# A change to a kernel

A Trainium2 kernel in raw Bass. Each change is traced through the code before it is run; then its result is given, and at the end why.

## The inputs

From the reference program:

~~~python
kernel_name = 'mk_perceiver_d2_seqx_r2_e4c3b0'
~~~

The reference program's inputs, by name, type and shape:

~~~text
x: float32 [1, 512, 512]
ctx_1024: float32 [1, 8192, 512]
mask_BxS2_bk0: bool [1, 8192]
mask_Bx1xSxS2_ik1: int32 [1, 1, 512, 8192]
L0_xattn_Wq: float32 [512, 512]
L0_xattn_bq: float32 [512]
L0_xattn_Wkv: float32 [1024, 512]
L0_xattn_bkv: float32 [1024]
L0_xattn_qn_w: float32 [32]
L0_xattn_qn_b: float32 [32]
L0_xattn_kn_w: float32 [32]
L0_xattn_kn_b: float32 [32]
L0_xattn_Wo: float32 [512, 512]
L0_xattn_bo: float32 [512]
L0_attn_w_qkv: float32 [512, 1536]
L0_attn_b_qkv: float32 [1536]
L0_attn_w_out: float32 [512, 512]
L0_attn_b_out: float32 [512]
L0_ffn_router: float32 [512, 8]
L0_ffn_W1: float32 [8, 512, 2048]
L0_ffn_W2: float32 [8, 2048, 512]
L1_xattn_Wq: float32 [512, 512]
L1_xattn_bq: float32 [512]
L1_xattn_Wk: float32 [512, 512]
L1_xattn_bk: float32 [512]
L1_xattn_Wv: float32 [512, 512]
L1_xattn_bv: float32 [512]
L1_xattn_Wo: float32 [512, 512]
L1_xattn_bo: float32 [512]
L1_attn_cantor_coords: float32 [1024]
L1_attn_Wq: float32 [512, 512]
L1_attn_Wk: float32 [512, 512]
L1_attn_Wv: float32 [512, 512]
L1_attn_Wo: float32 [512, 512]
L1_attn_bo: float32 [512]
L1_ffn_Wg: float32 [512, 8]
L1_ffn_W1: float32 [8, 512, 1024]
L1_ffn_W2: float32 [8, 1024, 512]
~~~

## The kernel

This version passes the check below. Parts that the changes do not touch are left out, as marked.

~~~python
import numpy as np
import concourse.bass as bass
from concourse import mybir
F32 = mybir.dt.float32
F32R = mybir.dt.float32r
BF16 = mybir.dt.bfloat16
I32 = mybir.dt.int32
U8 = mybir.dt.uint8
U32 = mybir.dt.uint32
ALU = mybir.AluOpType
ACT = mybir.ActivationFunctionType
AX = mybir.AxisListType
S, D, H, HD = 512, 512, 16, 32
# ... lines 14 to 20 stand in the diff
SCALE = float(np.float32(1.0) / np.sqrt(np.float32(32.0)))
class Tok:
    def __init__(self, nc, name, to):
        self.sem, self.name, self.to = nc.alloc_semaphore(name), name, to
class Queue:
    def __init__(self, name):
        self.name, self.items, self.stack = name, [], []
    def __call__(self, fn, tok=None, n=1):
        self.items.append(("op", fn, tok, n))
    def take(self, tok, n=1):
        assert tok.to == self.name, (tok.name, tok.to, self.name)
        self.items.append(("take", tok, n))
    def reach(self, tok, n):
        assert tok.to == self.name, (tok.name, tok.to, self.name)
        self.items.append(("reach", tok, n))
    def give(self, tok, n=1):
        self.items.append(("give", tok, n))
    def load(self, reg, src, lo, hi):
        self.items.append(("load", reg, src, lo, hi))
# ... lines 40 to 77 left out
    def add(name, x, dt=F32):
# ... lines 79 to 124 left out
def build(nc, a, out, stop=99, dbg=None):
    q = {n: Queue(n) for n in ("pe", "act", "dve", "pool", "sp")}
    pe, act, dve, pool, sp = (q[n] for n in ("pe", "act", "dve", "pool", "sp"))
    toks = {}
    def T(name, to):
        if name not in toks:
            toks[name] = Tok(nc, name, to)
        assert toks[name].to == to, name
        return toks[name]
    base = (nc.sbuf_base + 31) // 32 * 32
    def sb(name, shape, dt, at):
        size = int(np.prod(shape[1:])) * {F32: 4, F32R: 4, I32: 4, BF16: 2, U8: 1}[dt]
        assert at % 32 == 0 and base + at + size <= nc.sbuf_usable_end, (name, at, size)
        return nc.alloc_sbuf_tensor_at(name, shape, dt, offset=base + at)
    ps = nc.alloc_psum_tensor("ps", [128, 8, 512], F32)
    CARR, COFF = constants()
    CW, CA, CB = CARR.shape[1], COFF["og"][0], COFF["bk"][0]
    QST, KST, VT, RAW, CH, CL = 0, 32768, 65536, 73728, 81920, 90112
    PP, RR, AO, WK, WV, HL = 98304, 114688, 122880, 131072, 147456, 163840
    KC, SQ, STD, RSH, CON = 176128, 184320, 192512, 194560, 196608
    qst = sb("qst", [128, H, 512], F32R, QST)
    kst = sb("kst", [128, H, 512], F32R, KST)
    vt = sb("vt", [128, CHT, 512], F32, VT)
    raw = sb("raw", [128, CHT, 4, KT], F32, RAW)
    ch = sb("ch", [128, CHT, 4, KT], F32R, CH)
    cl = sb("cl", [128, CHT, 4, KT], F32R, CL)
    pp = sb("pp", [128, 8, 512], F32, PP)
    rr = sb("rr", [128, 4, 512], F32, RR)
# ... lines 153 to 163 left out
    xs = sb("xs", [128, 4, 512], F32, RR)
    bo = sb("bo", [128, 512], F32, HL + 8192)
    wqh = sb("wqh", [128, 4, 512], F32R, KST)
    y0 = sb("y0", [128, 4, 512], F32, KST + 8192)
    wq0 = sb("wq0", [128, 4, 512], F32, AO)
    wk0 = sb("wk0", [128, 4, 512], F32, KST + 24576)
    wv0 = sb("wv0", [128, 4, 512], F32, VT)
    wql = sb("wql", [128, 4, 512], F32R, AO)
    yth = sb("yth", [128, 4, 512], F32R, PP)
    ytl = sb("ytl", [128, 4, 512], F32R, PP + 8192)
    hp = sb("hp", [128, 2, 3, 512], F32R, PP)
    y1 = sb("y1", [128, 4, 512], F32, AO)
    chr_ = sb("chr", [128, 4, 512], F32, CH)
    wv1h, wv1l = (sb(n, [128, 4, 512], F32R, o) for n, o in (("wv1h", KC), ("wv1l", SQ)))
    tq = sb("tq", [128, 4, 512], F32, PP)
# ... lines 179 to 182 left out
    C = {k: conr[:, o - CB:o - CB + w] if dt == F32R else con[:, o:o + w * (2 if dt == BF16 else 4) // 4].bitcast(dt)
# ... lines 184 to 186 left out
    def sm(name, n, dt=F32, parts=128):
        nonlocal at
        if name not in small:
            small[name] = sb(name, [parts, n], dt, at)
            at += (n * 4 + 31) // 32 * 32
        return small[name]
    mrow = nc.dram_tensor("mrow", (67, KT), F32).ap()
    ends = nc.dram_tensor("ends_in", (2, S), F32).ap()
    often = nc.dram_tensor("often_in", (4, S), F32).ap()
    fr = {b: T("fr%d" % b, "pe") for b in range(8)}
    def load(dst, src, tok):
        sp(lambda e, R: e.dma_start(dst, src), tok, 16)
    m32 = sm("m32", 32, I32)[0:NT, :]
    m8 = m32.bitcast(U8)
    bcol = sm("bcol", 32)
    bcol1 = sm("bcol1", 12)
# ... lines 203 to 220 left out
    dchain = T("dchain", "dve")
    def chain(fn, tok=dchain):
        dve(fn, tok)
        if tok is dchain:
            dve.take(dchain)
# ... lines 226 to 228 left out
    def want(f):
        act(lambda e, R: e.activation(hot[:], C["one"], f), achain)
        act.take(achain)
# ... lines 232 to 267 left out
    def tell_all():
        for n in ("pe", "act", "dve", "pool", "sp"):
            dve.give(T("l_n_" + n, n))
# ... lines 271 to 277 left out
    def split_high(src, hi, ready, n):
        if ready is not None:
            act.take(ready, n)
        act(lambda e, R: e.activation(hi, src, ACT.Copy), T("w_hi", "dve"))
    def split_low(src, hi, lo, tok):
        dve.take(T("w_hi", "dve"))
        dve(lambda e, R: e.tensor_tensor(lo, src, hi.bitcast(F32), ALU.subtract), tok)
# ... lines 285 to 290 left out
    class Norm:
        def __init__(self, y, yh, yl, banks):
            self.y, self.yh, self.yl, self.banks = y, yh, yl, banks
            self.st, self.mv, self.sd, self.rs = sm("ln_st", 24), sm("ln_mv", 8), sm("ln_sd", 4), sm("ln_rs", 4)
        def stats(self, t):
            st, mv = self.st[:, 6 * t:6 * t + 6], self.mv[:, 2 * t:2 * t + 2]
            chain(lambda e, R: e.bn_stats(st, xs[:, t, :]))
            dve(lambda e, R: e.bn_aggr(mv, st), T("ln_v", "act"))
            act.take(T("ln_v", "act"))
            act(lambda e, R: e.activation(self.sd[:, t:t + 1], self.mv[:, 2 * t + 1:2 * t + 2], ACT.Sqrt, bias=eps5[:, 0:1]), T("ln_s", "dve"))
        def scaled(self, t):
            rs = self.rs[:, t:t + 1]
            dve.take(T("ln_s", "dve"))
            chain(lambda e, R: e.reciprocal(rs, self.sd[:, t:t + 1]))
            dve(lambda e, R: e.tensor_scalar(self.y[:, t, :], xs[:, t, :], self.mv[:, 2 * t:2 * t + 1], rs, ALU.subtract, ALU.mult), T("ln_y", "pe"))
        def turn(self, t):
            b = self.banks[t]
            pe.take(T("ln_y", "pe"))
            pe.take(fr[b])
            for c in range(4):
                pe(lambda e, R, c=c: e.transpose(ps[:, b, 128 * c:128 * c + 128], self.y[:, t, 128 * c:128 * c + 128], C["ident"]),
                   T("ln_t", "act") if c == 3 else None)
            act.take(T("ln_t", "act"))
            act(lambda e, R: e.activation(self.yh[:, :, 128 * t:128 * t + 128], ps[:, b, :].rearrange("p (c t) -> p c t", c=4), ACT.Copy),
                T("ln_rdy", "pe") if self.yl is None else T("ln_h", "dve"))
        def low(self, t):
            if self.yl is not None:
                dve.take(T("ln_h", "dve"))
                dve(lambda e, R: e.tensor_tensor(self.yl[:, :, 128 * t:128 * t + 128], ps[:, self.banks[t], :].rearrange("p (c t) -> p c t", c=4),
                                                 self.yh[:, :, 128 * t:128 * t + 128].bitcast(F32), ALU.subtract), T("ln_rdy", "pe"))
        def taken(self, t):
            pe.take(T("ln_rdy", "pe"))
            pe.give(fr[self.banks[t]])
    def product(o, wh, wl, xh, xl, tok, part=None):
# ... lines 325 to 327 left out
        for c, k in ops if part is None else ops[part * half:(part + 1) * half]:
            w, x = ((wh[c], xh[c]), (wl[c], xh[c]), (wh[c], xl[c]))[k]
            first, last = (c, k) == ops[0], (c, k) == ops[-1]
# ... lines 331 to 333 left out
    class Heads:
        def __init__(self, wh, wl, xh, xl, bias, norm, dst, is_q, mask=False, slot=None, kept=None):
# ... lines 336 to 341 left out
        def products(self, g, b, part=None):
# ... lines 343 to 347 left out
        def products_by_row(self, c, banks, ready):
            pe.take(ready)
            for g in range(4):
# ... lines 351 to 353 left out
                wh, wl = (w[:, c, 128 * g:128 * g + 128] for w in (self.wh, self.wl))
# ... lines 355 to 362 left out
        def drain(self, g, b):
            bias = self.bias[:, g:g + 1]
# ... lines 365 to 372 left out
        def low(self, g, b):
            if not self.norm:
                s, bias = self.slot(g), self.bias[:, g:g + 1]
# ... lines 376 to 380 left out
        def project(self, g, b, part=None):
# ... lines 382 to 410 left out
        def scale(self, g, b):
# ... lines 412 to 493 left out
    def values(k, b, part=None):
        if part in (None, 0):
# ... lines 496 to 539 left out
    def attend(before, after, mask=None):
# ... lines 541 to 558 left out
        def pv(s):
# ... lines 560 to 562 left out
            for j in range(4):
                tok = T("s_ps", "dve") if t == 3 else T("vt_free", "act") if g == 3 else None
                pe(lambda e, R, j=j: e.matmul(ps[32 * j:32 * j + 32, 4 + g % 2, :], vt[:, t, 128 * g + 32 * j:128 * g + 32 * j + 32],
                                              pp[:, 4 * (s % 2) + j, :], start=(t == 0), stop=(t == 3), skip_group_check=True), tok if j == 3 else None)
        def adds(s):
            t = s % 4
            if t == 1:
                dve.take(T("rr_free", "dve"))
            for u in range(4):
                x = pp[:, 4 * (s % 2) + u, :]
                dve.take(T("p_rdy", "dve"))
                if t == 1:
                    y = pp[:, 4 * (1 - s % 2) + u, :]
                    dve(lambda e, R, u=u, x=x, y=y: e.tensor_tensor(rr[:, u, :], x, y, ALU.add), T("pa_free", "act"))
                elif t:
                    dve(lambda e, R, u=u, x=x: e.tensor_tensor(rr[:, u, :], rr[:, u, :], x, ALU.add), T("pa", "dve"))
                    if u:
                        dve.take(T("pa", "dve"))
                        dve.give(T("pa_free", "act"))
            if t >= 2:
                dve.take(T("pa", "dve"))
                dve.give(T("pa_free", "act"))
                if t == 3:
                    dve.give(T("r_rdy", "pe"))
# ... lines 587 to 619 left out
    def sums(g, rr=rr):
        pe.take(T("r_rdy", "pe"))
        for j in range(4):
            pe(lambda e, R, j=j: e.matmul(ps[32 * j:32 * j + 32, 6, :], C["og"][:, 32 * g:32 * g + 32], rr[:, j, :], start=False, stop=False,
                                          skip_group_check=True), T("rr_free", "dve") if j == 3 else None)
    zb = sm("zb", 128)[:].bitcast(BF16)
# ... lines 626 to 629 left out
    yrows = nc.dram_tensor("yrows", (S * 2 + 256, D), F32).ap()
    xrows = nc.dram_tensor("xrows", (S * 2 + 256, D), F32).ap()
    pool(lambda e, R: e.memset(zb, 0.0), T("zb_p", "pool"))
    for w in (rsh, rsl):
        pool(lambda e, R, w=w: e.memset(w[:].bitcast(F32), 0.0), T("zb_p", "pool"))
    pool.take(T("zb_p", "pool"), 3)
    pool.give(T("pool_dve", "dve"))
    def center_and_split(w, of, also):
        for c in range(5):
# ... lines 639 to 644 left out
            if c:
                src, hi, lo, tok = of(c - 1)
                split_low(src, hi, lo, T(tok, "pe"))
    def start0(norm, hq):
# ... lines 649 to 709 left out
        for g in range(4):
            hq.drain(g, g)
# ... lines 712 to 714 left out
        dve.take(T("pool_dve", "dve"))
    def start1(norm):
        sp.take(T("xs_rdy", "sp"))
        sp(lambda e, R: e.dma_start(xsave, xs[:].rearrange("p t n -> p (t n)")), T("xsave", "sp"), 16)
# ... lines 719 to 723 left out
    def xattn(L, norm):
        p = "L%d_xattn_" % L
        if L == 0:
            act.give(T("raw_free", "sp"))
# ... lines 728 to 734 left out
            bias, bv = bcc, bcol[:, 8:12]
            qn, kn = (bcol[:, 12:13], bcol[:, 13:14]), (bcol[:, 14:15], bcol[:, 15:16])
        else:
            bias, bv, qn, kn = bcol1, bcol1[:, 8:12], None, None
        KB, VB = (7, 4, 5, 6), (7, 4, 7, 5)
        hq = Heads(wqh, wql, [yth[:, c, :] for c in range(4)], [ytl[:, c, :] for c in range(4)], bias[:, 0:4], qn, qst, True, kept=rr,
                   slot=(lambda g: g) if qn else None)
        hk = chunk_heads(bias[:, 4:8], kn)
        hk.slot = (lambda g: g) if kn else lambda g: (g + 2) % 4
        hk.done = T("key_rdy", "pe")
        if L == 0:
            start0(norm, hq)
# ... lines 747 to 751 left out
        row_of(qst[96:97], 66, 1)
        sp.take(T("q1", "sp"), 16)
        if kn:
            hk.products_by_row(0, KB, T("wk_rdy", "pe"))
            hq.deviation(0, False)
            hk.products_by_row(1, KB, T("wk_rdy", "pe"))
            hq.invert()
            for g in range(4):
                hq.scale(g, g)
            for c in range(2, 4):
                hk.products_by_row(c, KB, T("wk_rdy", "pe"))
            for g in range(4):
                hq.scaled(g, g)
                hq.part_high(g)
                if g:
                    hq.part_low(g - 1)
# ... lines 768 to 824 left out
        zero(rr, "rr_p")
        pool.give(T("r_rdy", "pe"))
        pool.give(T("pool_dve", "dve"))
# ... lines 828 to 846 left out
            pool.give(T("kc_free", "act"))
        dve.take(T("pool_dve", "dve"))
        pe.take(T("ones_rdy", "pe"))
        zero_sums()
        if L == 0:
            for k in range(16):
                pool(lambda e, R, k=k: e.dma_start((xrows, yrows)[k // 8][1024 + k % 8 * 32:1056 + k % 8 * 32, :].rearrange("p (b n) -> (p b) n", b=4), zb.bitcast(F32)), T("zr", "pool"), 16)
        hk.slot, hk.done = lambda g: g % 2, T("kst_rdy", "pe")
        for n in q:
            q[n].begin("loop", "nl", "i")
        load_chunk(lambda R: R["i"] + 2)
        load_mask(lambda R: R["i"] + 1)
# ... lines 859 to 866 left out
        def before(s):
# ... lines 868 to 877 left out
            if s in rbs:
                hk.scale(rbs[s], 5)
        def after(s):
# ... lines 881 to 889 left out
            last = {1: 3, 15: 0, 16: 1}.get(s)
# ... lines 891 to 906 left out
        def high(s):
            w, k, h, l, ld, tok = coming[s]
            split_high(w[:, k], h[:, k], ld if k == 0 else None, 16)
        def lower(s):
            w, k, h, l, ld, tok = coming[s]
            split_low(w[:, k], h[:, k], l[:, k], T(tok, "pe") if k == 3 else None)
        def first(s):
# ... lines 914 to 953 left out
        norm = Norm(y1, yth, ytl, (1, 2, 3, 6))
# ... lines 955 to 957 left out
    cnt, uni = sm("cnt", 64), sm("uni", 1)
# ... lines 959 to 969 left out
            pool(lambda e, R, c=c, d=d: e.tensor_scalar(d[:], msk[c % 2][:], 1, None, ALU.is_equal), T("ms", "pool"))
# ... lines 971 to 974 left out
                pool(lambda e, R: e.tensor_tensor(macc[:], macc[:], meq[:], ALU.add), T("ms", "pool"))
# ... lines 976 to 979 left out
            pool(lambda e, R, w=w: e.tensor_tensor(macc[:, 0:w], macc[:, 0:w], macc[:, w:2 * w], ALU.add), T("ms", "pool"))
            pool.take(T("ms", "pool"))
        pool(lambda e, R: e.tensor_tensor(cnt[:], macc[:, 0:64], macc[:, 64:128], ALU.add), T("ms_rdy", "dve"))
    def seen_keys():
        kt, k64, a64, u = sm("kt", 64), sm("keep0", 128), sm("act0", 1), sm("un", 64)
        dve.take(T("ms_rdy", "dve"))
        dve(lambda e, R: e.tensor_scalar(kt[:], cnt[:], 0.0, None, ALU.is_equal), dchain)
        dve(lambda e, R: e.tensor_scalar(u[:], cnt[:], float(S), None, ALU.is_equal), dchain)
        dve.take(dchain, 2)
        chain(lambda e, R: e.tensor_tensor(u[:], u[:], kt[:], ALU.add))
        chain(lambda e, R: e.tensor_reduce(uni[:], u[:], AX.X, ALU.min))
        dve.give(T("dve_pe", "pe"))
        pe.take(T("dve_pe", "pe"))
        pe.take(fr[7])
        pe(lambda e, R: e.transpose(ps[0:64, 7, 0:128], kt[:], C["ident"]), T("pe_dve", "dve"))
        dve.take(T("pe_dve", "dve"))
        chain(lambda e, R: e.tensor_copy(k64[0:NT, :], ps[0:64, 7, 0:128]))
        dve.give(fr[7])
        chain(lambda e, R: e.tensor_reduce(a64[0:NT, :], k64[0:NT, :], AX.X, ALU.max))
        list_rank(k64[0:NT, :], a64[0:NT, :])
        list_place(a64[0:NT, :])
        list_out()
# ... lines 1002 to 1203 left out
            pool(lambda e, R, t=t: e.tensor_tensor(xs[:, t, :], xs[:, t, :], bo[:], ALU.add), T("xb", "dve"))
# ... lines 1205 to 1237 left out
    def sattn(L, norm):
        yh, yl = ([w[:, c, :] for c in range(4)] for w in (yth, ytl))
        if L == 0:
            bias = bcol[:, 16:28]
# ... lines 1242 to 1246 left out
        else:
            bias = C["z12"]
# ... lines 1249 to 1252 left out
        hq = Heads(wvh, wvl, yh, yl, bias[:, 0:4], None, qst, True, slot=lambda g: 0)
# ... lines 1254 to 1363 left out
        def pv(s):
# ... lines 1365 to 1367 left out
            first, last = s % 4 == 0, s % 4 == 3
# ... lines 1369 to 1377 left out
        def adds(s):
            g, t = s // 4, order[s % 4]
            q0, w = queries_of(t)
            x, y = P[s % 3][:, :, 0:w], kc[:, :, q0:q0 + w]
            dve.take(T("p_rdy", "dve"))
            if g < 3:
                if s % 4 == 0 and g:
                    dve.take(T("rr_free", "dve"))
                if t in fresh:
                    dve(lambda e, R: e.tensor_copy(y, x), T("pa", "dve"))
                else:
                    dve(lambda e, R: e.tensor_tensor(y, y, x, ALU.add), T("pa", "dve"))
                dve.take(T("pa", "dve"))
                dve.give(T("pb_free", "act"))
                if s % 4 == 3:
                    dve.give(T("r_rdy", "pe"))
            else:
                for j in range(4):
                    pe(lambda e, R, j=j: e.matmul(ps[32 * j:32 * j + 32, 6, q0:q0 + w], C["og"][:, 32 * g:32 * g + 32], P[s % 3][:, j, 0:w],
                                                  start=False, stop=False, skip_group_check=True), T("s_ps", "dve") if s == 15 and j == 3 else None)
            if s % 4 == 3:
                dve.take(T("s_ps", "dve"))
                if g == 3:
                    dve.give(T("vt_free", "act"), 4)
                    dve.give(T("qk_done", "sp"))
                dve(lambda e, R: e.tensor_copy(ao[:, g, :], ps[:, 4 + g % 2, :]), fr[4 + g % 2])
        for s in range(17):
# ... lines 1405 to 1412 left out
            if s:
                pv(s - 1)
                adds(s - 1)
# ... lines 1416 to 1423 left out
        if L == 0:
            dve.give(T("rx_rdy", "pool"))
# ... lines 1426 to 1428 left out
        norm = Norm(y1, yt, None, (1, 2, 3, 6))
        finish(bias[:, 8:12], flat(ch), flat(cl), [wvh[:, g] for g in range(4)], [wvl[:, g] for g in range(4)], kc, 1, norm)
        dve.give(T("raw_free", "sp"))
        return norm
    ring = sb("ring", [128, 8, 4, 4, 128], F32, QST)
    yt = sb("yt", [128, 4, 512], F32, PP)
    ht = sb("ht", [128, 16, 256], F32, KC)
    xg = sb("xg", [128, 2, 512], F32, PP + 8192)
    xgt = sb("xgt", [128, 4, 256], F32, PP + 12288)
    yet = sb("yet", [128, 4, 256], F32, CH)
# ... lines 1439 to 1445 stand in the diff
        if "r_" + name not in small:
            small["r_" + name] = sb("r_" + name, [128, n], dt, ratt[0])
            ratt[0] += (n * 4 + 31) // 32 * 32
            assert ratt[0] <= RAW + 8192
        return small["r_" + name]
# ... lines 1451 to 1457 stand in the diff
            for c in range(4):
                pe(lambda e, R, c=c: e.matmul(ps[:, 4, 8 * t:8 * t + 8], yt[:, c, 128 * t:128 * t + 128], wr[:, 32 * L + 8 * c:32 * L + 8 * c + 8],
                                              start=c == 0, stop=c == 3),
                   T("pe_dve", "dve") if t == 3 and c == 3 else None)
        def parts(t):
            split(y1[:, t, :], y1h[:, t, :], y1l[:, t, :], None, 0, None)
# ... lines 1464 to 1476 left out
        chain(lambda e, R: e.tensor_copy(lg[:], ps[:, 4, 0:32]))
        dve.give(fr[4])
        gt = rs("gt", 256)
        S4 = [128, 4, 8, 8]
        v4 = gt[:].rearrange("p (t e f) -> p t e f", t=4, e=8)
# ... lines 1482 to 1497 stand in the diff
        for t in range(3):
            pe(lambda e, R, t=t: e.matmul(ps[:, 5, 8 * t + 8:32], C["onesb"],
                                          selb[:, 8 * t:8 * t + 8].rearrange("p (b e) -> p b e", b=1).broadcast_to([128, 3 - t, 8]),
                                          start=False, stop=t == 2, skip_group_check=True))
        for t in range(4):
            pe(lambda e, R, t=t: e.matmul(ps[:, 5, 32:40], C["onesb"], selb[:, 8 * t:8 * t + 8], start=t == 0, stop=t == 3, skip_group_check=True),
               T("pe_dve", "dve") if t == 3 else None)
        dve.take(T("pe_dve", "dve"))
        rx, gw, li = sm("rx", 8, I32), sm("gw", 8), sm("li", LW, I32)
        cnt = ps[:, 5, 32:40]
        p0, pf, first, lower, tx, fx = rs("p0", 32), rs("pf", 4), rs("first", 8), rs("lower", 64), rs("tx", 64), rs("fx", 8)
# ... lines 1509 to 1521 stand in the diff
        dve(lambda e, R: e.tensor_copy(rx[:], fx[:]), T("rx_rdy", "pool"))
        if L == 0:
            pool.reach(T("zr", "pool"), 256)
        pool.take(T("rx_rdy", "pool"))
        for k in range(2):
            for t in range(4):
                pool(lambda e, R, k=k, t=t: e.indirect_dma_start(xrows, bass.IndirectOffsetOnAxis(ap=rx[:, 4 * k + t:4 * k + t + 1].bitcast(U32), axis=0),
# ... lines 1529 to 1591 stand in the diff
        W = a["L%d_W" % L]
        rx, gw, li = sm("rx", 8, I32), sm("gw", 8), sm("li", LW, I32)
        if L == 0:
            pool.take(T("rx_rdy", "pool"))
            scan_mask(0)
        UN = ["u%d" % u for u in range(2 * NU)]
        def weights(row, u):
            sp(lambda e, R: e.dma_start(ring[:, u].rearrange("p f c n -> p (f c n)"), W[bass.ds(row(R) + u, 1)].rearrange("a p n -> (a p) n")),
               T("w_" + UN[u], "pe"), 16)
        sp.take(T("qk_done", "sp"))
        for u in range(2 * NU):
# ... lines 1603 to 1615 stand in the diff
        def turn_in():
            pe.take(T("xg_rdy", "pe"), 16)
            for t in range(2):
                pe.take(fr[6 + t])
                for c in range(4):
                    pe(lambda e, R, t=t, c=c: e.transpose(ps[:, 6 + t, 128 * c:128 * c + 128], xg[:, t, 128 * c:128 * c + 128], C["ident"]),
                       T("t_ps", "dve") if c == 3 else None)
        def turn_in_out():
            for t in range(2):
                dve.take(T("t_ps", "dve"))
                dve(lambda e, R, t=t: e.tensor_copy(xgt[:, :, 128 * t:128 * t + 128], ps[:, 6 + t, :].rearrange("p (c n) -> p c n", c=4)), fr[6 + t])
            dve.give(T("xg_free", "sp"))
        def turn_out():
            for b in range(4):
                pe.take(fr[b])
            for t in range(2):
                pe.take(fr[6 + t])
                for c in range(4):
                    pe(lambda e, R, t=t, c=c: e.transpose(ps[:, 6 + t, 128 * c:128 * c + 128], yet[:, c, 128 * t:128 * t + 128], C["ident"]),
                       T("t_ps", "dve") if c == 3 else None)
        def turn_out_out():
            dve.take(T("y_free", "dve"), 16)
            for t in range(2):
                dve.take(T("t_ps", "dve"))
# ... lines 1640 to 1643 left out
        def put_rows(at, done):
            sp.load("yr", at, 0, 2 * S)
            sp.take(T("ye_rdy", "sp"))
            sp(lambda e, R: e.dma_start(yrows[bass.ds(R["yr"], 256), :].rearrange("(t p) n -> p t n", p=128), ye[:]), done, 16)
        def item(N):
            if L == 0:
                want(ACT.Silu)
            for f in range(FT):
                b = 4 + f % 2
                if f % 4 == 0:
                    pe.take(T("w_" + UN[f // 4], "pe"), 16)
                if f > 1:
                    pe.take(fr[b])
                for c in range(4):
                    pe(lambda e, R, f=f, c=c, b=b: e.matmul(ps[:, b, 0:N], ring[:, f // 4, f % 4, c, :], xgt[:, c, 0:N], start=c == 0, stop=c == 3),
                       T("h_ps" + HE, HE) if c == 3 else None)
                he = q[HE]
                he.take(T("h_ps" + HE, HE))
                if f % 4 == 3:
# ... lines 1663 to 1665 left out
                else:
                    r = yt[:, f % 4, 0:N]
                    chain(lambda e, R, b=b, r=r: e.tensor_scalar(r, ps[:, b, 0:N], 0.0, None, ALU.max))
                    dve(lambda e, R, f=f, b=b, r=r: e.tensor_tensor(ht[:, f, 0:N], r, ps[:, b, 0:N], ALU.mult), fr[b])
# ... lines 1670 to 1672 left out
            for f in range(FT):
# ... lines 1674 to 1681 left out
                for d in range(4):
                    last = d == 3 and f % 4 == 3
                    pe(lambda e, R, f=f, d=d, u=u: e.matmul(ps[:, d, 0:N], ring[:, u, f % 4, d, :], ht[:, f, 0:N], start=f == 0, stop=f == FT - 1),
                       (T("h_ps" + YE, YE) if f == FT - 1 else T("wf_" + UN[u], "sp")) if last else None)
# ... lines 1686 to 1691 left out
            for d in range(4):
                if L == 0:
                    dve(lambda e, R, d=d: e.tensor_copy(yet[:, d, 0:N], ps[:, d, 0:N]), fr[d])
                else:
                    act(lambda e, R, d=d: e.activation(yet[:, d, 0:N], ps[:, d, 0:N], ACT.Copy), fr[d])
        def turn_first():
            pe.take(T("dve_pe", "pe"))
            for i in range(2):
                pe.take(fr[6 + i])
                for c in (2 * i, 2 * i + 1):
                    for t in range(4):
                        for w in (y1h, y1l):
# ... lines 1704 to 1714 stand in the diff
                return do(lo)
            mid = (lo + hi) // 2
            for x, y, *how in ((lo, mid, "if", lambda R: R["v"] < mid), (mid, hi, "else")):
# ... lines 1718 to 1722 left out
        def expert(k):
            item(NV[min(k, len(NV) - 1)])
            if k == len(NV):
                item(NV[-1])
        def step(row, w, prior, more=0):
            sp.take(T("xg_free", "sp"))
            take_rows(row, more)
            for u in range(2 * NU):
                if u == 2:
                    put_rows(prior, T("y_free", "dve"))
                sp.take(T("wf_" + UN[u], "sp"))
                weights(w, u)
        told = lambda o, k=0: lambda R: li[0:1, bass.ds(R["i"] + (o + k), 1)]
        HE, YE = ("act", "dve") if L == 0 else ("dve", "act")
        turn_first()
        for b in (4, 5, 6, 7):
            pe.take(fr[b])
# ... lines 1740 to 1747 stand in the diff
        for n in ("pe", "act", "dve", "pool", "sp"):
            q[n].take(T("l_n_" + n, n))
        sp.take(T("xs_rd", "sp"))
        if L == 0:
            scan_mask(1)
            load(wq0[:], a["L1_xattn_WqT"], T("ld_q1", "act"))
        for n in ("pe", "act", "dve"):
            q[n].begin("loop", NE, "i")
            q[n].load("v", told(WIDTH), 0, len(NV))
        tree(0, len(NV) + 1, expert)
        for n in ("pe", "act", "dve"):
            q[n].end()
        def second(v, row, w, prior):
            sp.load("v", v, 0, len(NV))
            sp.begin("if", lambda R: R["v"] > len(NV) - 1)
            step(row, w, prior, 256)
            sp.end()
        sp.begin("loop", NE - 1, "i")
        second(told(WIDTH), told(FIRST), lambda R: R["i"] * (2 * NU), told(PRIOR))
        step(told(FIRST, 1), lambda R: R["i"] * (2 * NU) + 2 * NU, told(PRIOR2))
        sp.end()
        last = lambda o, k=0: lambda R: li[0:1, o + NE - 1 + k:o + NE + k]
# ... lines 1770 to 1776 stand in the diff
        turn_out()
        for b in range(6):
            pe.give(fr[b])
        turn_out_out()
        put_rows(last(PRIOR, 1), T("yr_rdy", "pool"))
        if L == 0:
            dve.give(T("dve_act", "act"))
            act.take(T("dve_act", "act"))
# ... lines 1785 to 1805 stand in the diff
                dve.give(T("xs_rdy", "sp"))
            return None
        norm = Norm(y0, yth, ytl, (4, 5, 6, 7))
        for t in range(4):
            combine(t)
            norm.stats(t)
            if t:
                norm.scaled(t - 1)
                norm.turn(t - 1)
            if t > 1:
                norm.low(t - 2)
        dve.give(T("xs_rdy", "sp"))
        norm.scaled(3)
# ... lines 1819 to 1822 left out
    norm = xattn(0, Norm(y0, yth, ytl, (4, 5, 6, 7)))
    if stop > 1:
        norm = sattn(0, norm)
    if stop > 2:
        norm = moe(0, norm)
    if stop > 3:
        norm = xattn(1, norm)
    if stop > 4:
        norm = sattn(1, norm)
    if stop > 5:
        moe(1, norm)
    if stop < 6:
        dve.give(T("xs_rdy", "sp"), 4)
    for t in range(4):
        sp.take(T("xs_rdy", "sp"))
        sp(lambda e, R, t=t: e.dma_start(out[128 * t:128 * t + 128, :], xs[:, t, :]), T("out", "sp"), 16)
    sp.take(T("out", "sp"), 64)
    with nc.Block() as blk:
        for n, on in (("pe", blk.tensor), ("act", blk.scalar), ("dve", blk.vector), ("pool", blk.gpsimd), ("sp", blk.sync)):
# ... lines 1842 to 1844 left out
    A = {}
# ... lines 1846 to 1883 left out
    for L, r in ((0, "router"), (1, "Wg")):
# ... lines 1885 to 1900 left out
    A = arrange(inputs)
# ... lines 1902 to 1906 left out
~~~

## The check

Each version is built for the chip and then run in the instruction-level simulator with its race detector on. The run must end, and the outputs must be finite and agree with the reference within bounds. A version can fail by a data race, a semaphore race, a deadlock, NaN or inf, wrong values, a read of memory that it has not written, or a refusal by the build. The simulator fills memory that was never written with NaN and refuses most reads of bytes that still belong to an earlier tile. The race detector takes semaphore waits and drains, with what follows from them, as order. Queue order serves between TensorE's matmuls and transposes, except in the row-tile case below; on another engine it does not order a compute instruction's write after an earlier compute instruction's read, whatever the distance. It also counts as data races, when nothing orders them, two engines on one PSUM bank and 32-partition quadrant, reads included; two matmuls from different row tiles of one tiling mode into one bank and quadrant; and two Pool instructions in which different Q7 cores both read or both write the same 16 partitions, the cores being counted from each operand's start partition. A wait on an engine's compute instruction covers its earlier compute instructions. Most reads of SBUF or PSUM bytes last written under another tensor's name are refused, padding included.

## Change 1, to the kernel above

~~~diff
--- before.py
+++ after.py
@@ -14,7 +14,7 @@
 SK, KT, NT = 8192, 128, 64
 CHT = 4
 NE = 8
-NV = (96, 128, 144, 160, 192, 256)
+NV = (*range(96, 177, 8), 192, 224, 256)
 FIRST, WIDTH, PRIOR, PRIOR2, LW = 0, 9, 17, 26, 34
 NLIST = NT + CHT
 BIG = float(2.0 ** 100)
@@ -1439,7 +1439,7 @@
     ye = sb("ye", [128, 2, 512], F32, CL)
     y1h, y1l = (sb(n, [128, 4, 512], F32R, o) for n, o in (("y1h", KC), ("y1l", SQ)))
     pick = sb("pick", [128, 4, 256], F32R, CH + 4096)
-    yg = sb("yg", [128, 2, 4, 512], F32, QST)
+    yg0, yg1 = sb("yg0", [128, 4, 512], F32, RAW), sb("yg1", [128, 4, 512], F32, QST)
     wkr, wvr = (sb(n, [128, 4, 512], F32, o + 8192) for n, o in (("wkr", WK), ("wvr", WV)))
     ratt = [RAW]
     def rs(name, n, dt=F32):
@@ -1451,7 +1451,6 @@
     def route(L, norm):
         ES = [128, 4, 8]
         v3 = lambda t: t.rearrange("p (t e) -> p t e", t=4)
-        per_t = lambda t: t[:].rearrange("p (t e) -> p t e", e=1).broadcast_to(ES)
         lg = rs("lg", 32)
         def router(t):
             norm.taken(t)
@@ -1482,16 +1481,14 @@
         lf = lg[:].rearrange("p (t e f) -> p t e f", t=4, e=1).broadcast_to(S4)
         le = lg[:].rearrange("p (t e f) -> p t e f", t=4, f=1).broadcast_to(S4)
         ahead = C["ahead"].rearrange("p (t e f) -> p t e f", t=1, e=8).broadcast_to(S4)
-        rk, s12, s0 = rs("rk", 32), rs("s12", 64), rs("s0", 4)
+        tri = C["tri"].rearrange("p (t e f) -> p t e f", t=1, e=8).broadcast_to(S4)
+        rk, s12, sel = rs("rk", 32), rs("s12", 64), rs("self", 32)
         selb = rs("sel", 16)[:].bitcast(BF16)
         chain(lambda e, R: e.tensor_tensor(v4, lf, le, ALU.subtract))
         chain(lambda e, R: e.tensor_tensor(v4, v4, ahead, ALU.is_gt))
         chain(lambda e, R: e.tensor_reduce(v3(rk[:]), v4, AX.X, ALU.add))
         dve(lambda e, R: e.tensor_scalar(selb, rk[:], 1.5, None, ALU.is_lt), T("dve_pe", "pe"))
-        for k in range(2):
-            dve(lambda e, R, k=k: e.tensor_scalar(s12[:, 32 * k:32 * k + 32], rk[:], float(k), None, ALU.is_equal), dchain)
-        dve(lambda e, R: e.tensor_scalar(s0[:], v3(rk[:])[:, :, 0], 1.5, None, ALU.is_lt), dchain)
-        dve.take(dchain, 3)
+        chain(lambda e, R: e.tensor_scalar(sel[:], rk[:], 1.5, None, ALU.is_lt))
         pe.take(T("dve_pe", "pe"))
         pe.take(fr[5])
         pe(lambda e, R: e.matmul(ps[:, 5, 0:32], C["upb"], selb, start=True, stop=False, skip_group_check=True))
@@ -1509,13 +1506,39 @@
         l3 = lower[:].rearrange("p (e f) -> p e f", e=8)
         dve(lambda e, R: e.tensor_tensor(l3, cnt.rearrange("p (e f) -> p e f", e=1).broadcast_to([128, 8, 8]),
                                          C["tri"].rearrange("p (e f) -> p e f", e=8), ALU.mult), dchain)
-        dve(lambda e, R: e.scalar_tensor_tensor(out=pf[:], in0=v3(ps[:, 5, 0:32])[:, :, 0], scalar=1.0, in1=s0[:], op0=ALU.add, op1=ALU.mult), dchain)
+        dve(lambda e, R: e.scalar_tensor_tensor(out=pf[:], in0=v3(ps[:, 5, 0:32])[:, :, 0], scalar=1.0, in1=v3(sel[:])[:, :, 0], op0=ALU.add, op1=ALU.mult), dchain)
         dve.take(dchain, 2)
         dve(lambda e, R: e.tensor_reduce(first[:], l3, AX.X, ALU.add), dchain)
         for t in range(4):
             dve(lambda e, R, t=t: e.tensor_scalar(pick[:, t, :], C["slot"], pf[:, t:t + 1], None, ALU.is_equal), T("dve_pe", "pe") if t == 3 else dchain)
         dve.take(dchain, 4)
-        chain(lambda e, R: e.tensor_tensor(v3(p0[:]), v3(ps[:, 5, 0:32]), first[:].rearrange("p (t e) -> p t e", t=1).broadcast_to(ES), ALU.add))
+        width = rs("width", 8)
+        many, at2, pr, cmp_ = rs("many", 8), rs("at2", 8), rs("pr", 9), rs("cmp", 8 * len(NV))
+        cv = cmp_[:].rearrange("p (e k) -> p e k", e=8)
+        CV = [128, 8, len(NV)]
+        dve(lambda e, R: e.tensor_tensor(cv, cnt.rearrange("p (e k) -> p e k", k=1).broadcast_to(CV),
+                                         C["thr"].rearrange("p (e k) -> p e k", e=1).broadcast_to(CV), ALU.is_gt), dchain)
+        dve(lambda e, R: e.tensor_scalar(many[:], cnt, 256.0, 256.0, ALU.is_gt, ALU.mult), dchain)
+        dve(lambda e, R: e.scalar_tensor_tensor(out=at2[:], in0=cnt, scalar=256.0, in1=first[:], op0=ALU.is_gt, op1=ALU.mult), dchain)
+        dve(lambda e, R: e.memset(pr[:, 0:1], 0.0), dchain)
+        dve(lambda e, R: e.memset(li[:, FIRST + NE:FIRST + NE + 1], 0), dchain)
+        dve(lambda e, R: e.tensor_copy(li[:, FIRST:FIRST + NE], first[:]), dchain)
+        dve(lambda e, R: e.tensor_tensor(v3(p0[:]), v3(ps[:, 5, 0:32]), first[:].rearrange("p (t e) -> p t e", t=1).broadcast_to(ES), ALU.add), dchain)
+        dve.take(dchain, 7)
+        dve.give(fr[5])
+        dve(lambda e, R: e.tensor_reduce(width[:], cv, AX.X, ALU.add), dchain)
+        dve(lambda e, R: e.tensor_tensor(pr[:, 1:9], first[:], many[:], ALU.add), dchain)
+        dve.take(dchain, 2)
+        dve(lambda e, R: e.tensor_tensor(li[:, PRIOR2:PRIOR2 + NE], pr[:, 0:8], at2[:], ALU.max), dchain)
+        dve(lambda e, R: e.tensor_copy(li[:, PRIOR:PRIOR + NE + 1], pr[:]), dchain)
+        dve(lambda e, R: e.tensor_copy(li[:, WIDTH:WIDTH + NE], width[:]), dchain)
+        dve.take(dchain, 3)
+        tell_all()
+        l4 = sel[:].rearrange("p (t e f) -> p t e f", t=4, e=1).broadcast_to(S4)
+        chain(lambda e, R: e.tensor_tensor(v4, l4, tri, ALU.mult))
+        chain(lambda e, R: e.tensor_reduce(v3(rk[:]), v4, AX.X, ALU.add))
+        chain(lambda e, R: e.tensor_tensor(s12[:, 32:64], sel[:], rk[:], ALU.mult))
+        chain(lambda e, R: e.tensor_tensor(s12[:, 0:32], sel[:], s12[:, 32:64], ALU.subtract))
         chain(lambda e, R: e.tensor_tensor(tx[:].rearrange("p (k n) -> p k n", k=2), s12[:].rearrange("p (k n) -> p k n", k=2),
                                            p0[:].rearrange("p (k n) -> p k n", k=1).broadcast_to([128, 2, 32]), ALU.mult))
         chain(lambda e, R: e.tensor_reduce(fx[:], tx[:].rearrange("p (k e) -> p k e", e=8), AX.X, ALU.add))
@@ -1529,63 +1552,42 @@
                                                                  y1[:, t, :], None), T("xs_w", "pool"), 16)
         pool.reach(T("xs_w", "pool"), 128 * (L + 1))
         pool.give(T("xs_rd", "sp"))
-        width = rs("width", 8)
-        many, at2, pr, cmp_ = rs("many", 8), rs("at2", 8), rs("pr", 9), rs("cmp", 8 * len(NV))
-        cv = cmp_[:].rearrange("p (e k) -> p e k", e=8)
-        CV = [128, 8, len(NV)]
-        dve(lambda e, R: e.tensor_tensor(cv, cnt.rearrange("p (e k) -> p e k", k=1).broadcast_to(CV),
-                                         C["thr"].rearrange("p (e k) -> p e k", e=1).broadcast_to(CV), ALU.is_gt), dchain)
-        dve(lambda e, R: e.tensor_scalar(many[:], cnt, 256.0, 256.0, ALU.is_gt, ALU.mult), dchain)
-        dve(lambda e, R: e.scalar_tensor_tensor(out=at2[:], in0=cnt, scalar=256.0, in1=first[:], op0=ALU.is_gt, op1=ALU.mult), dchain)
-        dve(lambda e, R: e.memset(pr[:, 0:1], 0.0), dchain)
-        dve(lambda e, R: e.memset(li[:, FIRST + NE:FIRST + NE + 1], 0), dchain)
-        dve(lambda e, R: e.tensor_copy(li[:, FIRST:FIRST + NE], first[:]), dchain)
-        dve.take(dchain, 6)
-        dve.give(fr[5])
-        dve(lambda e, R: e.tensor_reduce(width[:], cv, AX.X, ALU.add), dchain)
-        dve(lambda e, R: e.tensor_tensor(pr[:, 1:9], first[:], many[:], ALU.add), dchain)
-        dve.take(dchain, 2)
-        dve(lambda e, R: e.tensor_tensor(li[:, PRIOR2:PRIOR2 + NE], pr[:, 0:8], at2[:], ALU.max), dchain)
-        dve(lambda e, R: e.tensor_copy(li[:, PRIOR:PRIOR + NE + 1], pr[:]), dchain)
-        dve(lambda e, R: e.tensor_copy(li[:, WIDTH:WIDTH + NE], width[:]), dchain)
-        dve.take(dchain, 3)
-        tell_all()
-    def gates(L):
-        lg, s12, tx, fx = rs("lg", 32), rs("s12", 64), rs("tx", 64), rs("fx", 8)
-        g1, g2, gw = rs("g1", 4), rs("g2", 4), sm("gw", 8)
-        if L == 1:
-            m, u, lt = rs("m", 4), rs("u", 32), rs("lt", 32)
-            v3 = lambda t: t[:].rearrange("p (t e) -> p t e", t=4)
-            per_t = lambda t: t[:].rearrange("p (t e) -> p t e", e=1).broadcast_to([128, 4, 8])
-            chain(lambda e, R: e.tensor_reduce(m[:], v3(lg), AX.X, ALU.max))
-            chain(lambda e, R: e.tensor_tensor(v3(lt), v3(lg), per_t(m), ALU.subtract))
+    def gates(L, part):
+        lg, s12, tx, fx, fu = rs("lg", 32), rs("s12", 64), rs("tx", 64), rs("fx", 8), rs("fu", 8)
+        g1, gw, m, u, lt = rs("g1", 4), sm("gw", 8), rs("m", 4), rs("u", 32), rs("lt", 32)
+        v3 = lambda t: t[:].rearrange("p (t e) -> p t e", t=4)
+        per_t = lambda t: t[:].rearrange("p (t e) -> p t e", e=1).broadcast_to([128, 4, 8])
+        two = lambda t: t[:].rearrange("p (k t) -> p k t", k=2)
+        per_k = lambda t: t[:].rearrange("p (k t) -> p k t", k=1).broadcast_to([128, 2, 4])
+        def chosen():
+            chain(lambda e, R: e.tensor_tensor(tx[:].rearrange("p (k n) -> p k n", k=2), s12[:].rearrange("p (k n) -> p k n", k=2),
+                                               lg[:].rearrange("p (k n) -> p k n", k=1).broadcast_to([128, 2, 32]), ALU.mult))
+            chain(lambda e, R: e.tensor_reduce(fx[:], tx[:].rearrange("p (k e) -> p k e", e=8), AX.X, ALU.add))
+        x, ex = ((fx, fu), (lt, u))[L]
+        if part == 0:
+            if L == 0:
+                chosen()
+                chain(lambda e, R: e.tensor_tensor(m[:], fx[:, 0:4], fx[:, 4:8], ALU.max))
+                chain(lambda e, R: e.tensor_tensor(two(fx), two(fx), per_k(m), ALU.subtract))
+            else:
+                chain(lambda e, R: e.tensor_reduce(m[:], v3(lg), AX.X, ALU.max))
+                chain(lambda e, R: e.tensor_tensor(v3(lt), v3(lg), per_t(m), ALU.subtract))
             dve.give(T("dve_act", "act"))
             act.take(T("dve_act", "act"))
-            act(lambda e, R: e.activation(u[:], lt[:], ACT.Exp), T("r_u", "dve"))
-            dve.take(T("r_u", "dve"))
+            act(lambda e, R: e.activation(ex[:], x[:], ACT.Exp), T("r_u", "dve"))
+            return
+        dve.take(T("r_u", "dve"))
+        if L == 1:
             chain(lambda e, R: e.tensor_reduce(m[:], v3(u), AX.X, ALU.add))
             chain(lambda e, R: e.reciprocal(g1[:], m[:]))
             chain(lambda e, R: e.tensor_tensor(v3(lg), v3(u), per_t(g1), ALU.mult))
-        chain(lambda e, R: e.tensor_tensor(tx[:].rearrange("p (k n) -> p k n", k=2), s12[:].rearrange("p (k n) -> p k n", k=2),
-                                           lg[:].rearrange("p (k n) -> p k n", k=1).broadcast_to([128, 2, 32]), ALU.mult))
-        chain(lambda e, R: e.tensor_reduce(fx[:], tx[:].rearrange("p (k e) -> p k e", e=8), AX.X, ALU.add))
-        a1, a2 = fx[:, 0:4], fx[:, 4:8]
-        if L == 0:
-            chain(lambda e, R: e.tensor_tensor(g2[:], a2, a1, ALU.subtract))
-            dve.give(T("dve_act", "act"))
-            act.take(T("dve_act", "act"))
-            act(lambda e, R: e.activation(g2[:], g2[:], ACT.Exp), T("r_u", "dve"))
-            dve.take(T("r_u", "dve"))
-            chain(lambda e, R: e.tensor_scalar(g1[:], g2[:], 1.0, None, ALU.add))
-            chain(lambda e, R: e.reciprocal(g1[:], g1[:]))
-            chain(lambda e, R: e.tensor_tensor(gw[:, 4:8], g2[:], g1[:], ALU.mult))
-            chain(lambda e, R: e.tensor_copy(gw[:, 0:4], g1[:]))
-        else:
-            chain(lambda e, R: e.tensor_tensor(g1[:], a1, a2, ALU.add))
+            chosen()
+        w = (fu, fx)[L]
+        chain(lambda e, R: e.tensor_tensor(g1[:], w[:, 0:4], w[:, 4:8], ALU.add))
+        if L == 1:
             chain(lambda e, R: e.tensor_scalar(g1[:], g1[:], 1e-8, None, ALU.add))
-            chain(lambda e, R: e.reciprocal(g1[:], g1[:]))
-            chain(lambda e, R: e.tensor_tensor(gw[:, 0:4], a1, g1[:], ALU.mult))
-            chain(lambda e, R: e.tensor_tensor(gw[:, 4:8], a2, g1[:], ALU.mult))
+        chain(lambda e, R: e.reciprocal(g1[:], g1[:]))
+        chain(lambda e, R: e.tensor_tensor(two(gw), two(w), per_k(g1), ALU.mult))
     def moe(L, norm):
         FT = 16 if L == 0 else 8
         NU = FT // 4
@@ -1603,13 +1605,15 @@
             weights(lambda R: 0, u)
         if L == 0:
             sp.take(T("raw_free", "sp"))
-            sp.give(T("raw_free", "sp"))
             for w, n in ((wkr, "k"), (wvr, "v")):
                 load(w[:], a["L1_xattn_W%sT" % n], T("ld_%s1" % n, "act"))
         route(L, norm)
         if L == 0:
             for w, h, n in ((wkr, wkh, "k"), (wvr, wvh, "v")):
                 split_high(w[:], h[:], T("ld_%s1" % n, "act"), 16)
+        def rows(dst, k, t, tok):
+            pool(lambda e, R: e.indirect_dma_start(dst[:, t, :], None, yrows, bass.IndirectOffsetOnAxis(ap=rx[:, 4 * k + t:4 * k + t + 1].bitcast(U32), axis=0)),
+                 tok, 16)
         def take_rows(at, more=0):
             sp.load("xb", at, 0, 1024 - more)
             sp(lambda e, R: e.dma_start(xg[:], xrows[bass.ds(R["xb"] + more, 256), :].rearrange("(t p) n -> p t n", p=128)), T("xg_rdy", "pe"), 16)
@@ -1704,11 +1708,13 @@
                             first, last = (t, w) == (0, y1h), (t, w) == (3, y1l)
                             pe(lambda e, R, i=i, c=c, t=t, w=w, first=first, last=last:
                                e.matmul(ps[:, 6 + i, 256 * (c % 2):256 * (c % 2) + 256], w[:, t, 128 * c:128 * c + 128], pick[:, t, :],
-                                        start=first, stop=last, skip_group_check=True), T("t_ps", "dve") if last and c % 2 else None)
+                                        start=first, stop=last, skip_group_check=True), (T("t_ps", "dve"), T("ln_t", "act"))[i] if last and c % 2 else None)
         def turn_first_out():
-            for i in range(2):
-                dve.take(T("t_ps", "dve"))
-                dve(lambda e, R, i=i: e.tensor_copy(xgt[:, 2 * i:2 * i + 2, :], ps[:, 6 + i, :].rearrange("p (c n) -> p c n", c=2)), fr[6 + i])
+            part = lambda i: (xgt[:, 2 * i:2 * i + 2, :], ps[:, 6 + i, :].rearrange("p (c n) -> p c n", c=2))
+            dve.take(T("t_ps", "dve"))
+            dve(lambda e, R: e.tensor_copy(*part(0)), fr[6])
+            act.take(T("ln_t", "act"))
+            act(lambda e, R: e.activation(*part(1), ACT.Copy), fr[7])
             dve.give(T("xg_free", "sp"))
         def tree(lo, hi, do):
             if hi - lo == 1:
@@ -1740,8 +1746,10 @@
         for b in (6, 7):
             pe.give(fr[b])
         dve.give(T("y_free", "dve"), 16)
-        gates(L)
+        want(ACT.Exp)
+        gates(L, 0)
         turn_first_out()
+        gates(L, 1)
         if L == 0:
             for w, h, l, n in ((wkr, wkh, wkl, "k"), (wvr, wvh, wvl, "v")):
                 split_low(w[:], h[:], l[:], T("w%s_rdy" % n, "pe"))
@@ -1770,7 +1778,17 @@
         second(last(WIDTH), last(FIRST), lambda R: (NE - 1) * 2 * NU, last(PRIOR))
         sp.take(T("xg_free", "sp"))
         take_rows(last(FIRST, 1))
-        put_rows(last(PRIOR2), T("y_free", "dve"))
+        put_rows(last(PRIOR2), T("yr_rdy", "pool"))
+        pool.take(T("yr_rdy", "pool"), 16)
+        pool.give(T("y_free", "dve"), 16)
+        for t in range(4):
+            rows(yg0, 0, t, T("zr", "pool"))
+        pool.reach(T("zr", "pool"), 320 + 64 * L)
+        for t in range(4):
+            pool(lambda e, R, t=t: e.scalar_tensor_tensor(out=xs[:, t, :], in0=yg0[:, t, :], scalar=gw[:, t:t + 1], in1=xs[:, t, :],
+                                                          op0=ALU.mult, op1=ALU.add), T("pool_dve", "dve"))
+        if L == 0:
+            pool.give(T("raw_free", "sp"))
         for u in range(2 * NU):
             sp.take(T("wf_" + UN[u], "sp"))
         sp.take(T("xg_free", "sp"))
@@ -1785,21 +1803,18 @@
             for c in range(4):
                 split_high(wq0[:, c], wqh[:, c], T("ld_q1", "act") if c == 0 else None, 16)
             want(ACT.Sqrt)
-            seen_keys()
             for c in range(4):
                 split_low(wq0[:, c], wqh[:, c], wql[:, c], T("wq_rdy", "pe") if c == 3 else None)
+            seen_keys()
         pool.take(T("yr_rdy", "pool"), 16)
         pool.give(T("pool_dve", "dve"))
         for t in range(4):
-            for k in range(2):
-                pool(lambda e, R, k=k, t=t: e.indirect_dma_start(yg[:, k, t, :], None, yrows, bass.IndirectOffsetOnAxis(ap=rx[:, 4 * k + t:4 * k + t + 1].bitcast(U32), axis=0)),
-                     T("yg%d" % t, "dve"), 16)
-        dve.take(T("pool_dve", "dve"))
+            rows(yg1, 1, t, T("yg%d" % t, "dve"))
+        dve.take(T("pool_dve", "dve"), 5)
         def combine(t):
-            dve.reach(T("yg%d" % t, "dve"), 32 * (L + 1))
-            for k in range(2):
-                chain(lambda e, R, k=k: e.scalar_tensor_tensor(out=xs[:, t, :], in0=yg[:, k, t, :], scalar=gw[:, 4 * k + t:4 * k + t + 1], in1=xs[:, t, :],
-                                                               op0=ALU.mult, op1=ALU.add))
+            dve.reach(T("yg%d" % t, "dve"), 16 * (L + 1))
+            chain(lambda e, R: e.scalar_tensor_tensor(out=xs[:, t, :], in0=yg1[:, t, :], scalar=gw[:, 4 + t:5 + t], in1=xs[:, t, :],
+                                                      op0=ALU.mult, op1=ALU.add))
         if L == 1:
             for t in range(4):
                 combine(t)
~~~

### Trace

1. The diff, in order.
- `NV` goes from 6 widths to 11 + 3 = 14.
- `yg` splits into `yg0` at RAW and `yg1` at QST, 8192 bytes each.
- `route`: `s0` goes, `sel` and `tri` come; `s12` is now split by expert index instead of rank. The list block (`width`, `many`, `pr`, `li`) and `tell_all()` move before the slot computation.
- `gates` has two parts, with new `fu`, `m`, `u` and `lt` for both layers.
- `moe`: `sp.give(T("raw_free"))` goes, and `rows` is added.
- `turn_first`: the bank 7 half goes to ACT through `ln_t`.
- The PRIOR2 put signals `yr_rdy`. Pool hands on `y_free`, gathers `yg0`, adds into `xs` and gives `raw_free`.
- `seen_keys` moves after the low splits. `combine` handles one choice only.

2. Widths. `range(96,177,8)` gives 96 to 176, eleven values. `cmp` is 8*14*4 = 448 bytes. `width` runs 0..14, the tree covers 0..15, and `expert(14)` does 256 twice. `second` tests `R["v"] > 13`, which agrees. The builder of `C["thr"]` is left out, but its consumer reshapes it to `len(NV)`. Scratch in RAW: lg 128, gt 1024, rk 128, s12 256, self 128, sel 64, p0 128, pf 32, first 32, lower 256, tx 256, fx 32, width, many and at2 96, pr 64, cmp 448, g1 32, m 32, u 128, lt 128, fu 32. That is about 3.4 KB of 8192.

3. Vector waits in `route`. `selb` signals `dve_pe`, then `chain(sel)` waits for a later instruction, which covers the read of `rk`. After `first`: one reduce and three picks on `dchain`, and `take 4`. The new block: cv, many, at2, two memsets, the FIRST copy and p0 make 7, and `take 7`. Then 2 and 3. `fr[5]` is given only after p0 and all uses of `cnt` have read bank 5. `li` is complete at `dve.take(dchain, 3)`, before `tell_all()`. Closed.

4. Are the two choices still a partition of `sel`? `tri` is the table that makes `first` from counts of lower experts, so `rk` becomes the number of chosen experts f < e: 0 for the lower choice, 1 for the higher. `sel*rk` goes to columns 32:64, and the remainder to 0:32. `rx` and `gw` use the same `s12`, so slots and gates match. The sum does not depend on that labelling apart from rounding.

5. `gates`. Layer 0: `chosen` rewrites `fx` only after the chain on `tx`, which covers the earlier `tensor_copy(rx, fx)`. Max is subtracted, ACT writes `fu`, and part 1 waits for `r_u`, sums, inverts and multiplies: a two-way softmax. Layer 1: `u` over its sum into `lg`, `chosen`, then `w=fx` with 1e-8. Every scratch name is written before it is read in each layer, so `yg0` lying over RAW between layers leaves no foreign read.

6. First turn. PE gives `t_ps` for i=0 and `ln_t` for i=1. Earlier `ln_t` increments were taken in `turn`. DVE reads bank 6, ACT reads bank 7, and each copy signals its `fr`. `pe.take(fr[b])` for 6 and 7 precedes `xgt` reads. `xg_free` now follows only the first `t_ps`; is `xg` still read by i=1? No: those matmuls read `y1h`, `y1l` and `pick`. `xg` covers PP+8192..12288, and `xgt` starts at 12288.

7. Early gather: are all rows of choice 0 there? The lower choice is expert 0..6 at most. PRIOR2 for entry 7 is `max(pr[7], at2[7])`. With at most 256 in expert 7 it is `first[6]+many[6]`, expert 6's last part. With more, it is `first[7]`, and `second` has already put PRIOR[7], again expert 6's last part. Earlier puts finished because `turn_out_out` takes `y_free` before the next `ye_rdy`. The final put covers rows from `first[7]` up, so it shares no row with choice 0. The gather and that put are unordered, yet disjoint in bytes; the scatters into `xrows` likewise run together on disjoint rows.

8. Semaphores there. The PRIOR2 put gives `yr_rdy` 16, pool takes 16, then gives `y_free` 16. DVE takes it in the last `turn_out_out`, and only then can `ye_rdy` permit the final put and the next `yr_rdy` 16. The two increments are ordered and there is no cycle. `zr`: 16 zeroings make 256, four gathers make 320, and in layer 1 384 = 320+64. Closed.

9. Pool adds. `gw` was written by chained DVE instructions before the `ye_rdy` that leads to `yr_rdy`, so pool sees it. `xs` has no DVE access until `dve.take(T("pool_dve"), 5)`, and 4 adds + 1 give = 5. All operands are SBUF fp32, none in PSUM; each add touches its own `t` columns. `yg1` waits 16*(L+1): one gather per t. Its place at QST is inside the old `yg`, with the gather still after the final `yr_rdy`, which follows all ring reads.

10. `raw_free`. Pool's give follows the adds with no take between. Elsewhere the code takes `pa` before `dve.give(pa_free)`, so a give seems not to cover completion; the Trainium skill's PSUM page says an increment on a sequencer-only instruction is not a completion signal. Can SP load `raw` over `yg0` while an add still reads? `start1` begins with `sp.take(T("xs_rdy", "sp"))`, and DVE gives `xs_rdy` after all four combines, hence after the 5 of `pool_dve`. Any raw load queued on SP from there on is ordered after the adds. A load inside `list_out` or the other left-out lines would not be; those lines are not shown.

11. Count of `raw_free`: the sattn give is taken in `moe`, and the removed SP give is replaced by pool's, so the next layer finds the same total. Pool reaches it without needing anything from layer 1.

12. `seen_keys` after the low splits: DVE takes `w_hi` four times from ACT's four splits, and ACT waits only for `ld_q1` and earlier signals. PE's transposes for `seen_keys` wait on DVE, which waits on nothing behind them. Closed.

13. Weighing: no certain fault is found. The riskiest new access is pool's read of `yg0` and `xs` beside later SP and DVE work; `dve.take(T("pool_dve", "dve"), 5)`, with `xs_rdy` after it, closes it on the printed lines. The remaining doubt is the uncovered `raw_free`, a possible data race. The forecast is a pass.

Verdict before the run: it passes the check (chance of passing: 70 in 100).

### Result

The version was refused by the build.

~~~text
ValueError: I-19866: Engine Pool is invalid for TensorScalarPtr instruction. Must be DVE. A scalar_tensor_tensor runs only on the Vector engine (DVE), and the compiler refuses the program. Use nc.vector.scalar_tensor_tensor
  line 1857, in <lambda>: on(lambda e, n=n: q[n].run(e))
  line 48, in run: self._run(e, self.items, {})
  line 52, in _run: ins = it[1](e, R)
  line 1788, in <lambda>: pool(lambda e, R, t=t: e.scalar_tensor_tensor(out=xs[:, t, :], in0=yg0[:, t, :], scalar=gw[:, t:t + 1], in1=xs[:, t, :],
~~~

## Trying a fix

The message refuses `TensorScalarPtr` on Pool and points at the `scalar_tensor_tensor` of line 1788. Change 1 set this off by queuing choice 0's multiply-add on `pool`; before it, `combine` did both choices on DVE. Step 9 checked operands, memory and counts, but not whether Pool has this instruction. The other printed `scalar_tensor_tensor` calls are on DVE. To stay on Pool, a repair must form `yg0 * gw + xs` from instructions Pool accepts. Printed Pool code already uses `tensor_tensor`, so a broadcast multiply and an add keep the early sum on Pool; moving it to DVE would undo that. The add reads the product, so a Pool wait must stand between them. Step 10's doubt is mended here too: `raw_free` should follow the adds' completion, not only their issue.

~~~diff
--- before.py
+++ after.py
@@ -1786,6 +1786,10 @@
         pool.reach(T("zr", "pool"), 320 + 64 * L)
         for t in range(4):
-            pool(lambda e, R, t=t: e.scalar_tensor_tensor(out=xs[:, t, :], in0=yg0[:, t, :], scalar=gw[:, t:t + 1], in1=xs[:, t, :],
-                                                          op0=ALU.mult, op1=ALU.add), T("pool_dve", "dve"))
+            pool(lambda e, R, t=t: e.tensor_tensor(yg0[:, t, :], yg0[:, t, :], gw[:, t:t + 1].broadcast_to([128, 512]), ALU.mult), T("zb_p", "pool"))
+        pool.take(T("zb_p", "pool"), 4)
+        for t in range(4):
+            pool(lambda e, R, t=t: e.tensor_tensor(xs[:, t, :], xs[:, t, :], yg0[:, t, :], ALU.add), T("zb_p", "pool"))
+        pool.take(T("zb_p", "pool"), 4)
+        pool.give(T("pool_dve", "dve"), 4)
         if L == 0:
             pool.give(T("raw_free", "sp"))
~~~

Pool now runs only `tensor_tensor`. Four products are counted on `zb_p` before the adds, and four adds before `pool_dve` and `raw_free`. The `pool_dve` total stays 4 + 1, and `zb_p` stays balanced at its printed uses. No space is added. The new risks are the zero-step broadcast on Pool and left-out uses of these tokens. The refusal came before any simulation, so a race elsewhere in this large change may still show; a pass is the likelier outcome. Chance of passing: 66 in 100.

The patched version passed the check.

The pass confirms that the build takes the multiply and add as `tensor_tensor` on Pool, and that the check finds no other fault; the patched version was not run on a chip. The patch cures the fault and keeps the early sum on Pool. It gives up the per-add signal: `pool_dve` now comes after all four adds, though DVE takes 5 at once anyway. The wait before `raw_free` was not tested alone. The sentence "Pool now runs only `tensor_tensor`" holds for this multiply and add only: Pool still runs `memset`, `tensor_scalar` and DMAs elsewhere.

## Why change 1 failed

The deciding rule is the builder's, stated in its refusal: `scalar_tensor_tensor` belongs to the Vector engine alone. Before the change `combine` issued both choices through `chain`, which queues on `dve`, so the same instruction was legal there. `Queue` only stores the lambdas, so the opcode meets its engine when the Pool queue is run inside `nc.Block()`. Dtype, shape and memory play no part.

On a chip. The build refuses this version, so no program exists and nothing reaches a chip.

The trace in hindsight. Step 9 went wrong. It stopped at "All operands are SBUF fp32, none in PSUM" and so assumed that an opcode legal on Vector is legal on Pool. The diff itself shows the move: the removed `combine` issued the fused instruction through `chain`, the added line through `pool`, while printed Pool compute uses `tensor_scalar`, `tensor_tensor` and `memset`. On the printed lines, that marks the opcode as new to the engine.

Step 13 named the same instruction as the riskiest, but only for ordering. Step 10's doubt, a `raw_free` give with no take after the adds, was never put to a run, because the refusal came first. The patched version has not got it: `pool.take(T("zb_p", "pool"), 4)` stands before the give. The scratch sum in step 2, 3424 bytes, and the counts 7, 5 and `320 + 64 * L` recount correctly. Step 2's "the tree covers 0..15" holds only with 15 left out: the leaves of `tree(0, len(NV) + 1, expert)` are 0 to 14.

To carry over. When a change moves a compute instruction to another engine's queue, check the opcode itself against that engine, besides its operands and waits.
